# A change to a kernel

A Trainium2 kernel in raw Bass. Each change is traced through the code before it is run; then its result is given, and at the end why.

## The inputs

The reference program's inputs, by name, type and shape:

~~~text
x: float32 [16, 128, 128]
ctx_1024: float32 [16, 128, 128]
L0_attn_gamma1: float32 [128]
L0_attn_beta1: float32 [128]
L0_attn_wq: float32 [128, 16, 8]
L0_attn_wk: float32 [128, 16, 8]
L0_attn_wv: float32 [128, 16, 8]
L0_attn_wo: float32 [16, 8, 128]
L0_attn_w1: float32 [128, 512]
L0_attn_b1: float32 [512]
L0_attn_w2: float32 [512, 128]
L0_attn_b2: float32 [128]
L0_xattn_q_w: float32 [128, 128]
L0_xattn_q_b: float32 [128]
L0_xattn_kv_w: float32 [256, 128]
L0_xattn_kv_b: float32 [256]
L0_xattn_qn_w: float32 [8]
L0_xattn_qn_b: float32 [8]
L0_xattn_kn_w: float32 [8]
L0_xattn_kn_b: float32 [8]
L0_xattn_out_w: float32 [128, 128]
L0_xattn_out_b: float32 [128]
L0_ffn_W1: float32 [8, 128, 512]
L0_ffn_b1: float32 [8, 512]
L0_ffn_W2: float32 [8, 512, 128]
L0_ffn_b2: float32 [8, 128]
~~~

## The kernel

This version passes the check below. Parts that the changes do not touch are left out, as marked.

~~~python
from contextlib import ExitStack
import numpy as np
import concourse.bass as bass
from concourse import mybir
F32 = mybir.dt.float32
BF16 = mybir.dt.bfloat16
I32 = mybir.dt.int32
U32 = mybir.dt.uint32
ALU = mybir.AluOpType
ACT = mybir.ActivationFunctionType
AX = mybir.AxisListType
P = 128
B = 16
H = 16
HD = 8
GB = 4
G = B // GB
W = GB * P
NTOK = B * P
NF = 4
NE = 8
SLOTS = B + NE - 1
AHEAD = 2
EARLY = 4
REGION = P + NTOK
ROW = P + 4
STAB = 0.001
LN_EXP = "natural_log_exp_and_others"
# ... lines 29 to 38 left out
CONSTS = ("ident", "center", "mean8", "same_head", "rotate", "cos", "sin", "lower", "ones", "row0")
SMALL = 416
def constants():
# ... lines 42 to 48 left out
    scale = HD ** -0.5
# ... lines 50 to 72 left out
def decoder_layer(nc, x, ctx_in, attn_w, w1, w2, col_params, row_params, xw, eW1, eb1, eW2, eb2, consts, ones_row,
# ... lines 74 to 76 left out
    out_rows = out.rearrange("b s e -> (b s) e")
    with ExitStack() as ctx:
        def sb(name, shape, dt=F32):
            return ctx.enter_context(nc.sbuf_tensor(name, shape, dt))
        def sem(name):
            return ctx.enter_context(nc.semaphore(name))
        X = sb("X", [P, NTOK])
        N = sb("N", [P, NTOK])
        LNT = sb("LNT", [P, NTOK])
        QP = sb("QP", [P, NTOK])
        KP = sb("KP", [P, NTOK])
        V = sb("V", [P, NTOK])
        ADD = sb("ADD", [P, NTOK])
        CTX = sb("CTX", [P, NTOK])
        KVS = sb("KVS", [P, B, P + H])
        PART = sb("PART", [P, 2, 3, W], BF16)
# ... lines 93 to 112 left out
        XS = kpk_f[:, 0:(SLOTS + 1) * ROW].rearrange("p (s r) -> p s r", r=ROW)
        XST = qpk_f[:, 0:(SLOTS + 1) * P]
        HE = kpk_f[:, (SLOTS + 1) * ROW:(SLOTS + 1) * ROW + 2 * NF * P].rearrange("p (c t) -> p c t", c=2 * NF)
        XE = PART[:, :, :, :].rearrange("p a n w -> p (a n w)").bitcast(F32)[:, 0:EARLY * ROW].rearrange("p (s r) -> p s r", r=ROW)
        XET = qpk_f[:, (SLOTS + 1) * P:(SLOTS + 1) * P + EARLY * P]
        early_at = (SLOTS + 1) * ROW + 2 * NF * P
        HEE = [kpk_f[:, early_at + n * 2 * NF * P:early_at + (n + 1) * 2 * NF * P].rearrange("p (c t) -> p c t", c=2 * NF) for n in range(2)]
        RESE, OUTNE, XBSE = (qpk_f[:, 4096 + n * EARLY * P:4096 + (n + 1) * EARLY * P].rearrange("p (s e) -> p s e", e=P) for n in range(3))
        C = sb("C", [P, len(CONSTS) * P + SMALL])
# ... lines 122 to 127 left out
        slot_no = C[:, len(CONSTS) * P + 192:len(CONSTS) * P + 192 + SLOTS + 1]
        slot_end = C[:, len(CONSTS) * P + 224:len(CONSTS) * P + 224 + SLOTS + 1]
# ... lines 130 to 146 left out
        EB2P = LNT[:, 0:NE * P].rearrange("p (e d) -> p e d", e=NE)
# ... lines 148 to 155 left out
        rti = sb("rti", [P, 2, B], I32)
# ... lines 157 to 165 left out
        first = sb("first", [P, NE + 1])
        later = V[:, 3 * W:3 * W + (SLOTS + 1) * (NE - 1)].rearrange("p (t e) -> p t e", e=NE - 1)
        skipped = V[:, W:W + 2 * (SLOTS + 1) * (NE - 1)].rearrange("p (a t e) -> p a t e", a=2, e=NE - 1)
        skip = sb("skip", [P, 2, NE - 1])
        free = sb("free", [P, NE])
        slot_at = sb("slot_at", [P, 3, SLOTS + 1])
        cnti = sb("cnti", [P, NE + 1], I32)
        rowi = sb("rowi", [P, SLOTS + 1], I32)
        fill = XW[:, :, :].rearrange("p n e -> p (n e)")[:, 0:ROW]
        XC = ADD[:, 4 * P:5 * P]
# ... lines 176 to 186 stand in the diff
        slot_from = sb("slot_from", [P, SLOTS + 1])
        class_step = sb("class_step", [P, NE - 1])
        estE = sb("estE", [P, EARLY, 6])
        emvE = sb("emvE", [P, EARLY, 4])
        tokE = sb("tokE", [P, EARLY], U32)
        est = sb("est", [P, 6])
        emv = sb("emv", [P, 4])
        tok_next = sb("tok_next", [P, 1], U32)
        tok_u = sb("tok_u", [P, 1], U32)
        ps = ctx.enter_context(nc.psum_tensor("ps", [P, 8, W], F32))
# ... lines 197 to 267 left out
        s_rt = sem("s_rt"); s_rt_pool = sem("s_rt_pool")
        s_oh = sem("s_oh"); s_rank = sem("s_rank")
        s_ranked = sem("s_ranked"); s_pos = sem("s_pos"); s_cnt = sem("s_cnt")
        s_fillm = sem("s_fillm"); s_sort = sem("s_sort"); s_pad = sem("s_pad"); s_rows = sem("s_rows"); s_xs = [sem(f"s_xs{n}") for n in range(AHEAD + 1)]; s_landed = sem("s_landed"); s_xc = sem("s_xc")
        s_xsT = sem("s_xsT"); s_xst = sem("s_xst")
        s_sort_early = sem("s_sort_early"); s_early = sem("s_early"); s_xe = sem("s_xe");
        s_hE = sem("s_hE"); s_haE = sem("s_haE"); s_yE = sem("s_yE"); s_xbE = sem("s_xbE")
        s_emvE = sem("s_emvE"); s_outE = sem("s_outE")
        s_eb2 = sem("s_eb2")
        s_h = sem("s_h"); s_ha = sem("s_ha"); s_hb = sem("s_hb"); s_ye = sem("s_ye")
        s_xb = sem("s_xb"); s_res = sem("s_res"); s_est = sem("s_est"); s_emv = sem("s_emv")
        s_elv = sem("s_elv"); s_ers = sem("s_ers"); s_outn = sem("s_outn")
        s_next = sem("s_next"); s_out = sem("s_out")
        def registers(values, engine, low, high):
# ... lines 282 to 288 stand in the diff
            xv = x.rearrange("b s e -> s b e")
            for g in range(G):
                sp.dma_start(rows_of(X, g), xv[:, g * GB:(g + 1) * GB, :]).then_inc(ld_x[g], 16)
                if g == 0:
                    sp.dma_start(C[:, 0:2 * P], consts[:, 0:2 * P]).then_inc(ld_mats, 16)
            sp.dma_start(cols[:, 0:12], col_params).then_inc(ld_small, 16)
            sp.dma_start(CTX[:, :].rearrange("p (b e) -> p b e", b=B), ctx_in.rearrange("b s e -> s b e")).then_inc(ld_ctx, 16)
            sp.dma_start(WA[:, :, :], attn_w.rearrange("n e f -> e n f")).then_inc(ld_attn, 16)
            sp.dma_start(XW[:, :, :], xw.rearrange("n o i -> o n i")).then_inc(ld_xw, 16)
            sp.dma_start(C[:, 2 * P:], consts[:, 2 * P:]).then_inc(ld_const, 16)
            sp.dma_start(rows[:, :, :], row_params[None, :, :].to_broadcast([P, 3, P])).then_inc(ld_rows, 16)
            sp.dma_start(W1[:, :], w1).then_inc(ld_ffn, 16)
            sp.dma_start(W2[:, :, :], w2.rearrange("(c p) e -> p c e", p=P)).then_inc(ld_ffn, 16)
            for r in (KROWS, HALF + KROWS):
                sp.dma_start(KPK[r:r + 1, :, :], ones_row).then_inc(ld_ones, 16)
            def write_parts(t, g):
                for n in range(3):
                    sp.wait_ge((s_hi, s_mid, s_lo)[n][t], g + 1)
                    for m in [m for m, part in enumerate((TERMS_K, TERMS_Q)[t]) if part == n]:
                        sp.dma_start(packed_scr[t][:, :, m, :, cs(g)].rearrange("r d i s -> (r d) i s"), PART[:, g % 2, n, :]).then_inc(s_scr[t][g % 2], 16)
            def read_packed(t, g):
                sp.wait_ge(s_scr[t][g % 2], 16 * len(TERMS_K) * (g // 2 + 1))
                if t == 1 and g == 1:
                    sp.wait_ge(s_f2, 3)
                for r in range(2):
                    sp.dma_start((KPK, QPK)[t][HALF * r:HALF * r + KROWS, :, cs(g)],
                                 packed_scr[t][r].rearrange("d m i s -> (d m) i s")[:, :, cs(g)]).then_inc(s_pack[t][g], 16)
            sp.wait_ge(s_fillm, 2)
            sp.dma_start(sorted_scr.rearrange("(h r) c -> r h c", r=REGION)[0:P], fill[:, None, :].to_broadcast([P, NE, ROW])).then_inc(s_pad, 16)
# ... lines 318 to 322 left out
            sp.wait_ge(s_n8[0], G)
            sp.wait_ge(s_kc, G)
            sp.wait_ge(s_v2, G)
            sp.dma_start(EB1[:, :, :], eb1).then_inc(ld_exp, 16)
            sp.dma_start(EW1[:, :, :], eW1.rearrange("e d f -> d e f")).then_inc(ld_exp, 16)
# ... lines 328 to 330 left out
            sp.wait_ge(s_f2, G)
            eW2_rows = eW2.rearrange("e (c p) d -> p e c d", p=P)
            sp.dma_start(EW2[:, 0:NE // 2, :, :], eW2_rows[:, 0:NE // 2]).then_inc(ld_exp, 16)
            sp.wait_ge(s_early, 1)
            early = registers(early_rowi[0:1, :], mybir.EngineType.SP, 0, NTOK)
            sp.wait_ge(s_pad, 16)
            sp.wait_ge(s_sort_early, 16 * 2 * GB)
            for n in range(EARLY):
# ... lines 339 to 355 stand in the diff
            for n in range(SLOTS + 1 - AHEAD, SLOTS + 1):
                relay(n)
        @block.tensor
        def _(pe):
            mm = nc.tensor.matmul
            def transposes(bank, src, g, done, k=GB):
                for j in range(k):
                    last = nc.tensor.transpose(ps[:, bank, j * P:(j + 1) * P], blk(src, g * GB + j), K["ident"])
                last.then_inc(done, 1)
            def keep_clock(n, bank=7):
                for _ in range(n):
# ... lines 367 to 649 left out
            def project(g):
                pe.wait_ge(s_oTs, g + 1)
                pe.wait_ge(s_on, min(GB * (g + 1) + 1, B))
                for j in range(GB):
                    last = mm(ps[:, 4, j * P:(j + 1) * P], blk(QP, g * GB + j), XWT[:, 3, :], start=True, stop=True)
                last.then_inc(s_pr, 1)
# ... lines 656 to 680 left out
            for u in range(4 * B):
# ... lines 682 to 698 left out
                if r == 2 and b > GB and b % GB == 2:
                    project(b // GB - 1)
# ... lines 701 to 716 left out
            def early_transposes():
                pe.wait_ge(s_xe, 16 * EARLY)
                for n in range(EARLY):
                    last = nc.tensor.transpose(ps[:, 5, n * P:(n + 1) * P], XE[:, n, 0:P], K["ident"])
                last.then_inc(s_oT, 1)
            def early_up(n):
                for c in range(2 * NF):
                    if n >= 1 and c % 2 == 0:
                        pe.wait_ge(s_haE, NF * (n - 1) + c // 2 + 1)
                    last = mm(ps[:, c // 2, (c % 2) * P:(c % 2 + 1) * P], EW1[:, c // NF, (c % NF) * P:(c % NF + 1) * P],
# ... lines 727 to 744 stand in the diff
            early_up(0)
            early_up(1)
            early_down(0)
            pe.wait_ge(s_ranked, G - 1)
            ranks(G - 1)
# ... lines 750 to 759 stand in the diff
            for h in range(NE):
                if h == NE // 2 - 1:
                    pe.wait_ge(ld_exp2, 16)
                with pe.Fori(reg[h], reg[h + 1]) as t:
                    pe.wait_ge(s_xst, t + 1)
                    for c in range(2 * NF):
                        e = (h + c // NF) % NE
                        last = mm(ps[:, c // 2, (c % 2) * P:(c % 2 + 1) * P], EW1[:, e, (c % NF) * P:(c % NF + 1) * P],
                                  XST[:, bass.ds(t * P, P)], start=True, stop=True)
# ... lines 769 to 772 left out
                    pe.wait_ge(s_res, t + 1)
# ... lines 774 to 778 left out
                    last.then_inc(s_ye, 1)
        @block.scalar
        def _(act):
            A = nc.scalar.activation
            def inv_std(n, g, eps):
                act.wait_ge(s_mv, G * n + g + 1)
                b = slice(g * GB, (g + 1) * GB)
                A(lnv[:, n, b], mv[:, n, b, 1], ACT.Ln, bias=eps).then_inc(s_lnv, 1)
                act.wait_ge(s_lnv, G * n + g + 1)
                A(rstd[:, n, b], lnv[:, n, b], ACT.Exp, scale=-0.5).then_inc(s_rstd, 1)
            nc.scalar.preload_act_table_set(LN_EXP)
            for g in range(G):
                inv_std(0, g, 1e-6)
            def affine_T(n, g):
                act.wait_ge(s_nT, G * n + g + 1)
                A(LNT[:, cs(g)], ps[:, g % 2, :], ACT.Identity, bias=BETA, scale=GAMMA).then_inc(s_lnT[n], 1)
            def square(t, g, done_mm, bias):
                act.wait_ge(done_mm, g + 1)
                if t == 1:
                    A(V[:, cs(g)], ps[:, head_bank(t, g), :], ACT.Identity, bias=bias)
                A(SQ[t][:, cs(g)], ps[:, head_bank(t, g), :], ACT.Square, bias=bias).then_inc(s_sq[t], 1)
            def head_inv_std(t, g):
                act.wait_ge(s_var[t], g + 1)
                A(RS[t][:, cs(g)], ps[:, var_bank(t, g), :], ACT.Ln, bias=1e-6).then_inc(s_lv[t], 1)
                act.wait_ge(s_lv[t], g + 1)
                A(RS[t][:, cs(g)], RS[t][:, cs(g)], ACT.Exp, scale=-0.5).then_inc(s_rs[t], 1)
            def high_part(t, g):
# ... lines 806 to 810 left out
                nc.scalar.copy(PART[:, g % 2, 0, :], (KN, ADD)[t][:, cs(g)]).then_inc(s_hi[t], 1)
# ... lines 812 to 856 left out
            def gelu_rows(g):
                act.wait_ge(s_f2, g + 1)
                A(LNT[:, cs(g)], ps[:, 2 + g % 2, :], ACT.Gelu, bias=B2C).then_inc(s_g2, 1)
            for g in range(G + 1):
# ... lines 861 to 867 left out
                if g < G:
                    for c in range(NF):
# ... lines 870 to 872 left out
                        A(HT[g % 2][:, c, :], ps[:, 4 + c, :], ACT.Gelu, bias=B1C[:, c:c + 1]).then_inc(s_g1, 1)
# ... lines 874 to 883 left out
                if g == G:
                    nc.scalar.preload_act_table_set(LN_EXP)
# ... lines 886 to 891 left out
            nc.scalar.preload_act_table_set(LN_EXP)
            def negate_max(b):
# ... lines 894 to 896 left out
                A(NEGM[:, b % RING, :], ps[0:H, 7, 0:P], ACT.Copy, scale=-1.0).then_inc(s_negm, 1)
# ... lines 898 to 921 left out
            def inv_std_x2(g):
                act.wait_ge(s_y2, g + 1)
                b = slice(g * GB, (g + 1) * GB)
                A(lnv[:, 3, b], mv[:, 3, b, 1], ACT.Ln, bias=1e-5).then_inc(s_elv, 1)
                act.wait_ge(s_elv, g + 1)
                A(rstd[:, 3, b], lnv[:, 3, b], ACT.Exp, scale=-0.5).then_inc(s_ers, 1)
            for u in range(4 * B):
# ... lines 929 to 932 left out
                A(EXPS[:, u % 4, :], ps[:, 2 + u % 2, :], ACT.Exp).then_inc(s_exp, 1)
# ... lines 934 to 942 left out
                    negate_max(b + 2)
                if r == 2 and b >= 1:
                    copy_results(b - 1)
                if r == 3 and b > GB and b % GB == 1:
                    copy_oT(b // GB - 1)
                if r == 1 and b >= 2 * GB and b % GB == 0:
                    inv_std_x2(b // GB - 2)
# ... lines 950 to 955 stand in the diff
                    act.wait_ge(s_yE, n - 1)
                for k in range(NF):
                    act.wait_ge(s_hE, NF * n + k + 1)
# ... lines 959 to 984 stand in the diff
                    for k in range(2):
                        act.wait_ge(s_h, t * 4 + k + 1)
                        for c in (2 * k, 2 * k + 1):
# ... lines 988 to 997 stand in the diff
            n_st = [0]
            def mean_var(src, n, g, done):
                for j in range(GB):
                    b = g * GB + j
                    nc.vector.bn_stats(st[:, b, :], src(b)).then_inc(s_st, 1)
                    n_st[0] += 1
                for j in range(GB):
                    b = g * GB + j
                    dve.wait_ge(s_st, n_st[0] - GB + 1 + j)
                    last = nc.vector.bn_aggr(mv[:, n, b, :], st[:, b, :])
                last.then_inc(done, 1)
            def normalise(dst, src, n, g, ready, done):
                dve.wait_ge(ready, G * (n % 3) + g + 1)
                for j in range(GB):
                    b = g * GB + j
                    last = ts(dst(b), src(b), mv[:, n, b, 0:1], rstd[:, n, b:b + 1], ALU.subtract, ALU.mult)
                last.then_inc(done, 1)
            for g in range(G + 1):
                if g < G:
                    dve.wait_ge(ld_x[g], 16)
                    mean_var(lambda b: blk(X, b), 0, g, s_mv)
                if g >= 1:
                    normalise(lambda b: blk(N, b), lambda b: blk(X, b), 0, g - 1, s_rstd, s_norm)
            for g in range(G):
                dve.wait_ge(s_q, g + 1)
                ts(QP[:, cs(g)], ps[:, 2 + g % 2, :], 0.0, STAB, ALU.max, ALU.add).then_inc(s_qp, 1)
                dve.wait_ge(s_kv, g + 1)
                ts(KP[:, cs(g)].rearrange("p (n j e) -> p n j e", n=2, j=2), kv_rows(g)[:, :, :, 0, :], 0.0, STAB, ALU.max, ALU.add).then_inc(s_kp, 1)
            def head_norm(t, g, bias):
                dve.wait_ge(s_rs[t], g + 1)
                if t == 0:
                    stt(out=KN[:, cs(g)], in0=ps[:, head_bank(t, g), :], scalar=bias, in1=KS[:, cs(g)],
                        op0=ALU.add, op1=ALU.mult).then_inc(s_n8[t], 1)
                else:
                    tt(V[:, cs(g)], V[:, cs(g)], KP[:, cs(g)], ALU.mult).then_inc(s_n8[t], 1)
# ... lines 1033 to 1046 left out
            for g in range(G):
# ... lines 1048 to 1051 left out
                tt(o[:, :, :, 0:P], kvs_rows(g)[:, :, :, 0:P], K["same_head"][:, None, None, :].to_broadcast([P, 2, 2, P]), ALU.mult)
                tt(o[:, :, :, P:P + H], kvs_rows(g)[:, :, :, P:P + 1].to_broadcast([P, 2, 2, H]),
                   head_mask[:, None, None, :].to_broadcast([P, 2, 2, H]), ALU.mult).then_inc(s_kvsm, 1)
            head_norm(0, 0, KBC)
            for g in range(G):
# ... lines 1057 to 1063 left out
                for j in range(GB):
# ... lines 1065 to 1067 left out
                    last = tt(blk(KP, b).rearrange("p (h d) -> p h d", d=HD), o.rearrange("p (h d) -> p h d", d=HD),
                              RD[:, b, :][:, :, None].to_broadcast([P, H, HD]), ALU.mult)
                last.then_inc(s_att, 1)
            head_norm(0, 1, KBC)
            for g in range(G):
# ... lines 1073 to 1075 left out
                tt(ADD[:, cs(g)], ps[:, 2 + g % 2, :], X[:, cs(g)], ALU.add).then_inc(s_add, 1)
# ... lines 1077 to 1083 left out
            def first_sum(g):
                dve.wait_ge(s_yT, g + 1)
                dve.wait_ge(s_2x, g + 1)
                tt(LNT[:, cs(g)], ps[:, 2 + g % 2, :], X[:, cs(g)], ALU.add).then_inc(s_y, 1)
# ... lines 1088 to 1091 left out
            def times_sin(g):
                dve.wait_ge(s_rot, g + 1)
                tt(QP[:, cs(g)].rearrange("p (b s) -> p b s", b=GB), bank_rows(rot_bank(g)),
                   K["sin"][:, None, :].to_broadcast([P, GB, P]), ALU.mult).then_inc(s_t2, 1)
            def add_rotation(g):
# ... lines 1097 to 1100 left out
                tt(ADD[:, cs(g)], ADD[:, cs(g)], QP[:, cs(g)], ALU.add).then_inc(s_qh, 1)
# ... lines 1102 to 1112 left out
            def maxima(u):
# ... lines 1114 to 1119 left out
                nc.vector.tensor_reduce(M[:, b % RING, c:c + 4], bank_rows(u % 2), AX.X, ALU.max).then_inc(s_max, 1)
            def attention_rows(b):
# ... lines 1122 to 1125 left out
                tt(blk(KP, b).rearrange("p (j f a d) -> p f j a d", j=4, f=2, a=2), o[:, :, :, :, 0:HD],
                   RD[:, b, :].rearrange("p (f j a) -> p f j a", f=2, j=4)[:, :, :, :, None].to_broadcast([P, 2, 4, 2, HD]), ALU.mult).then_inc(s_on, 1)
            def add_x1(g):
                dve.wait_ge(s_pr, g + 1)
                dve.wait_ge(s_x1b, g + 1)
                tt(N[:, cs(g)], ps[:, 4, :], X[:, cs(g)], ALU.add).then_inc(s_y, 1)
                dve.wait_ge(s_y, G + g + 1)
            def row_stats(g, j):
                b = g * GB + j
                nc.vector.bn_stats(st[:, b, :], blk(N, b)).then_inc(s_st, 1)
                n_st[0] += 1
                if j == GB - 1:
                    dve.wait_ge(s_st, n_st[0])
                    for b in range(g * GB, (g + 1) * GB):
                        last = nc.vector.bn_aggr(mv[:, 3, b, :], st[:, b, :])
                    last.then_inc(s_y2, 1)
            def normalise_x2(g):
                normalise(lambda b: X2[:, b, 0:P], lambda b: blk(N, b), 3, g, s_ers, s_x2v)
            steps = [0]
            def step(ins):
                steps[0] += 1
                ins.then_inc(s_rt, 1)
                dve.wait_ge(s_rt, steps[0])
            def experts(g):
                bs = slice(g * GB, (g + 1) * GB)
                SUM, WHOLE = (rt[:, n, bs] for n in range(2))
                dve.wait_ge(s_ers, g + 1)
                step(tt(two[:, :, :], rows_of(N, g)[:, :, 0:2], mv[:, 3, bs, 0:1].to_broadcast([P, GB, 2]), ALU.subtract))
                step(tt(two[:, :, :], two[:, :, :], rstd[:, 3, bs][:, :, None].to_broadcast([P, GB, 2]), ALU.mult))
                step(tt(SUM, two[:, :, 0], two[:, :, 1], ALU.add))
                step(tt(above[:, :, :], SUM[:, :, None].to_broadcast([P, GB, 2 * BOUND]),
                        whole_at[:, None, :].to_broadcast([P, GB, 2 * BOUND]), ALU.is_ge))
                step(nc.vector.tensor_reduce(WHOLE, above[:, :, :], AX.X, ALU.add))
                step(tt(above[:, :, :].rearrange("p b (e m) -> p b e m", e=NE),
                        WHOLE[:, :, None, None].to_broadcast([P, GB, NE, 2 * BOUND // NE]),
                        same_expert[:, None, :, :].to_broadcast([P, GB, NE, 2 * BOUND // NE]), ALU.is_equal))
                step(nc.vector.tensor_reduce(OH[:, bs, :], above[:, :, :].rearrange("p b (e m) -> p b e m", e=NE), AX.X, ALU.add))
            def count_experts(g):
                dve.wait_ge(s_oh, g)
                for b in range(g * GB, (g + 1) * GB - 1):
                    step(tt(CUM[:, b + 1, :], CUM[:, b, :], OH[:, b, :], ALU.add))
# ... lines 1167 to 1169 left out
            def place(g):
                bs = slice(g * GB, (g + 1) * GB)
                HH = rt[:, 6, bs]
                dve.wait_ge(s_rank, g + 1)
                if g >= 1:
                    dve.wait_ge(s_pos, g)
                tt(rank[:, :, :], ps[:, 7, 0:GB * NE].rearrange("p (b e) -> p b e", e=NE), OH[:, bs, :],
                   ALU.mult).then_inc(s_ranked, 1)
                dve.wait_ge(s_ranked, g + 1)
                step(nc.vector.tensor_reduce(HH, rank[:, :, :], AX.X, ALU.add))
                nc.vector.tensor_copy(posu[:, bs], HH).then_inc(s_pos, 1)
            def early_table():
                nc.vector.memset(early_rows[:, :], 0.0)
                step(ts(early_end[:, :], ps[:, 7, (GB + 1) * NE:(GB + 1) * NE + 1], -float(P), None, ALU.add))
                step(ts(early_row[:, :], slot_end[:, 0:EARLY], early_end[:, 0:1], None, ALU.min))
                nc.vector.tensor_copy(early_rowi[:, :], early_row[:, :]).then_inc(s_early, 1)
                step(ts(early_whole[:, :], slot_end[:, 0:EARLY], early_end[:, 0:1], None, ALU.is_le))
# ... lines 1187 to 1195 left out
            for u in range(4 * B):
# ... lines 1197 to 1209 left out
                if u == 4 * (3 * GB + 3):
                    mean_var(lambda b: blk(N, b), 3, 2, s_y2)
                if u == 4 * 3 * GB:
                    place(0)
                if u == 4 * (3 * GB + 1) + 1:
                    experts(1)
                    count_experts(1)
                    normalise_x2(1)
# ... lines 1218 to 1231 stand in the diff
            place(G - 1)
            step(nc.vector.tensor_copy(free[:, :], ps[:, 7, GB * NE:(GB + 1) * NE]))
            step(ts(early_late[:, :], slot_end[:, 1:EARLY + 1], float(P), free[:, 0:1], ALU.add, ALU.is_le))
            step(tt(early_late[:, :], early_late[:, :], early_whole[:, :], ALU.mult))
# ... lines 1236 to 1242 stand in the diff
            tt(skip[:, 1, :], free[:, 1:NE], free[:, 0:NE - 1], ALU.subtract)
            step(nc.vector.tensor_reduce(cnt[:, 0, :], more[:, :, :], AX.X, ALU.add))
            nc.vector.memset(first[:, :], 0.0)
            step(ts(cnt[:, 0, :], cnt[:, 0, :], 1.0, None, ALU.add))
            stt(out=skip[:, 0, :], in0=cnt[:, 0, 0:NE - 1], scalar=-float(P), in1=class_step[:, :], op0=ALU.mult, op1=ALU.add)
# ... lines 1248 to 1312 stand in the diff
            nc.gpsimd.memset(V1[:, :, P:P + 1], 1.0).then_inc(s_v1, 1)
            nc.gpsimd.memset(VA[0][:, :], 0.0).then_inc(s_va1, 1)
            nc.gpsimd.memset(VA[1], 0.0).then_inc(s_va1, 1)
            pool.wait_ge(s_va1, 2)
            for n in range(2):
                for a in range(2):
                    c = 2 * a * (HD + 1) + HD
                    nc.gpsimd.memset(VAUG[n][:, :, :, c:c + 1], 1.0).then_inc(s_va1, 1)
# ... lines 1321 to 1323 left out
            def low(t, g, src, rest):
                pool.wait_ge(s_hi[t], g + 1)
                tt(rest[:, cs(g)], src[:, cs(g)], PART[:, g % 2, 0, :], ALU.subtract).then_inc(s_r1[t], 1)
                pool.wait_ge(s_mid[t], g + 1)
                tt(PART[:, g % 2, 2, :], rest[:, cs(g)], PART[:, g % 2, 1, :], ALU.subtract).then_inc(s_lo[t], 1)
            def key_parts(g):
                pool.wait_ge(s_n8[0], g + 1)
                ts(KN[:, cs(g)], KN[:, cs(g)], KNW, KNB, ALU.mult, ALU.add).then_inc(s_aff[0], 1)
# ... lines 1332 to 1334 left out
            for g in range(G):
                pool.wait_ge(s_add, g + 1)
                tt(X[:, cs(g)], X[:, cs(g)], ADD[:, cs(g)], ALU.add).then_inc(s_2x, 1)
            key_parts(2)
            key_parts(3)
            def x1_plus_bias(g):
                pool.wait_ge(s_norm, G * 2 + g + 1)
                tt(rows_of(X, g), rows_of(N, g), rows[:, 2, :][:, None, :].to_broadcast([P, GB, P]), ALU.add).then_inc(s_x1b, 1)
            def query_affine(g):
                pool.wait_ge(s_n8[1], g + 1)
                ts(V[:, cs(g)], V[:, cs(g)], QNW, QNB, ALU.mult, ALU.add).then_inc(s_aff[1], 1)
                pool.wait_ge(s_aff[1], g + 1)
                tt(rows_of(ADD, g), rows_of(V, g), K["cos"][:, None, :].to_broadcast([P, GB, P]), ALU.mult).then_inc(s_t1, 1)
# ... lines 1348 to 1350 left out
            low(1, 0, ADD, KP)
            query_affine(1)
            low(1, 1, ADD, KP)
            query_affine(2)
            query_affine(3)
            low(1, 2, ADD, KP)
            low(1, 3, ADD, KP)
# ... lines 1358 to 1362 left out
            nc.gpsimd.tensor_copy(X2[:, :, P:ROW], token_no[:, :, None].to_broadcast([P, B, ROW - P]))
            pool.wait_ge(s_qc, G)
            pool.dma_start(EB2, eb2[None, :, :].to_broadcast([P, NE, P])).then_inc(s_out, 16)
            pool.wait_ge(s_out, 16)
            tt(EB2P[:, 0:NE - 1, :], EB2[:, 0:NE - 1, :], EB2[:, 1:NE, :], ALU.add)
            tt(EB2P[:, NE - 1, :], EB2[:, NE - 1, :], EB2[:, 0, :], ALU.add).then_inc(s_eb2, 1)
            pool.wait_ge(s_eb2, 1)
            ts(EB2P[:, :, :], EB2P[:, :, :], 0.5, 1.0, ALU.mult, ALU.mult).then_inc(s_eb2, 1)
# ... lines 1371 to 1375 left out
            def normalise_rows(g):
                pool.wait_ge(s_ers, g + 1)
                for j in range(GB):
                    b = g * GB + j
                    last = ts(X2[:, b, 0:P], blk(N, b), mv[:, 3, b, 0:1], rstd[:, 3, b:b + 1], ALU.subtract, ALU.mult)
                last.then_inc(s_x2, 1)
            def route_first():
# ... lines 1383 to 1388 left out
                pool_step(ts(SIGN, SUM, 0.0, 2.0, ALU.is_ge, ALU.mult))
                pool_step(ts(SIGN, SIGN, -1.0, 1.0, ALU.add, ALU.mult))
                pool_step(tt(MAG, SUM, SIGN, ALU.mult))
                pool_step(nc.gpsimd.tensor_copy(whole, MAG))
                pool_step(nc.gpsimd.tensor_copy(NEAR, whole))
                pool_step(tt(UP, NEAR, MAG, ALU.subtract))
                pool_step(ts(UP, UP, 0.0, 1.0, ALU.is_gt, ALU.mult))
                pool_step(tt(NEAR, NEAR, UP, ALU.subtract))
                pool_step(tt(HH, NEAR, SIGN, ALU.mult))
                pool_step(ts(MAG, HH, 1.0 / NE, 4.0, ALU.mult, ALU.add))
                pool_step(nc.gpsimd.tensor_copy(whole, MAG))
                pool_step(nc.gpsimd.tensor_copy(NEAR, whole))
                pool_step(tt(MAG, MAG, NEAR, ALU.subtract))
                pool_step(ts(UP, MAG, 0.0, float(NE), ALU.is_lt, ALU.mult))
                pool_step(ts(MAG, MAG, float(NE), 1.0, ALU.mult, ALU.mult))
                pool_step(tt(HH, MAG, UP, ALU.add))
                pool_step(tt(OH[:, bs, :], HH[:, :, None].to_broadcast([P, GB, NE]), expert_no[:, None, :].to_broadcast([P, GB, NE]),
                             ALU.subtract))
                pool_step(ts(OH[:, bs, :], OH[:, bs, :], 0.0, 1.0, ALU.is_equal, ALU.mult))
# ... lines 1408 to 1413 left out
            def scatter(g):
                pool.wait_ge(s_pos, g + 1)
                pool.wait_ge((s_x2, s_x2v)[g % 2], g // 2 + 1)
                for b in range(g * GB, (g + 1) * GB):
                    if g == 0:
                        pool.wait_ge(s_sc, 50 + 2 * b)
                    pool.indirect_dma_start(sorted_scr, bass.IndirectOffsetOnAxis(ap=posu[:, b:b + 1], axis=0),
                                            X2[:, b, :], None).then_inc(s_sort_early if g < 2 else s_sort, 16)
            normalise_rows(0)
            route_first()
            scatter(0)
            scatter(1)
            normalise_rows(2)
            scatter(2)
            scatter(3)
# ... lines 1429 to 1439 stand in the diff
            nc.gpsimd.memset(tok_next[:, :], int(NO_TOKEN)).then_inc(s_next, 1)
            def slot_out(n):
                pool.wait_ge(s_cnt, 1)
                pool.wait_ge(s_outn, n)
# ... lines 1444 to 1451 stand in the diff
                with pool.Fori(reg[h], reg[h + 1]) as t:
                    pool.wait_ge(s_xsT, t + 1)
                    pool.wait_ge(s_res, t + 1)
# ... lines 1455 to 1463 stand in the diff
def kernel(**inputs):
    import numpy as _np
    import concourse.bacc as _bacc
    from concourse import mybir as _mybir
    from concourse.bass_utils import run_bass_kernel_spmd as _run
    nc = _bacc.Bacc("TRN2", target_bir_lowering=False, num_devices=1)
    arrays, args = {}, []
# ... lines 1471 to 1485 left out
    give("in_col_params_dram", _np.stack(
        [a["L0_attn_gamma1"], a["L0_attn_beta1"], a["L0_xattn_q_b"], kv_b[:P]]
        + [per_head(a[f"L0_xattn_{n}"]) for n in ("qn_w", "qn_b", "kn_w", "kn_b")]
        + list(a["L0_attn_b1"].reshape(NF, P)), 1))
    give("in_row_params_dram", _np.stack([a["L0_attn_b2"], kv_b[P:], a["L0_xattn_out_b"]]))
    kv_w = a["L0_xattn_kv_w"]
    place = _np.arange(H)
    head = 8 * (place % 4 // 2) + 2 * (place // 4) + place % 2
# ... lines 1494 to 1501 left out
    args.append(nc.dram_tensor("out_0_dram", (B, P, P), F32, kind="ExternalOutput").ap())
# ... lines 1503 to 1505 left out
~~~

## The check

Each version is built for the chip and then run in the instruction-level simulator with its race detector on. The run must end, and the outputs must be finite and agree with the reference within bounds. A version can fail by a data race, a semaphore race, a deadlock, NaN or inf, wrong values, a read of memory that it has not written, or a refusal by the build. The simulator fills memory that was never written with NaN and refuses most reads of bytes that still belong to an earlier tile.

## Change 1, to the kernel above

~~~diff
--- before.py
+++ after.py
@@ -176,11 +176,14 @@
         XBS = ADD[:, 0:P]
         RES = ADD[:, P:3 * P].rearrange("p (a e) -> p a e", a=2)
         OUTN = ADD[:, 3 * P:4 * P]
+        OUTL = ADD[:, 5 * P:6 * P]
         early_end = sb("early_end", [P, 1])
         early_row = sb("early_row", [P, EARLY])
         early_rowi = sb("early_rowi", [P, EARLY], I32)
         early_whole = sb("early_whole", [P, EARLY])
         early_late = sb("early_late", [P, EARLY])
+        first_row = sb("first_row", [P, 1])
+        first_rowi = sb("first_rowi", [P, 1], I32)
         early_skip = sb("early_skip", [P, EARLY])
         early_rows = sb("early_rows", [P, NE])
         free_late = sb("free_late", [P, NE])
@@ -282,7 +285,11 @@
             return nc.values_load_multi_w_load_instructions(
                 values, engines=[engine], min_val=low, max_val=high)[1]
         def first_slots(engine):
-            return registers(cnti[0:1, :], engine, 0, SLOTS)
+            return [0] + class_ends(engine, 1, NE + 1)
+        def class_ends(engine, a, b):
+            return list(registers(cnti[0:1, a:b], engine, 0, SLOTS))
+        def early_done(h):
+            return min(max(h - 1, 0), EARLY)
         block = ctx.enter_context(nc.Block())
         @block.sync
         def _(sp):
@@ -339,17 +346,19 @@
                 sp.dma_start(XE[:, n, :], sorted_scr[bass.ds(early[n], P), :]).then_inc(s_xe, 16)
             sp.wait_ge(s_pv, 4 * B)
             sp.dma_start(EW2[:, NE // 2:NE, :, :], eW2_rows[:, NE // 2:NE]).then_inc(ld_exp2, 16)
-            sp.wait_ge(s_rows, 1)
             def slot_rows(first, last):
                 return registers(rowi[0:1, first:last], mybir.EngineType.SP, 0, NE * REGION - P)
             def relay(n):
                 sp.wait_ge(s_xs[n % (AHEAD + 1)], 16 * (n // (AHEAD + 1) + 1))
                 sp.sem_inc(s_landed, 1)
-            row = slot_rows(0, 3)
+            sp.wait_ge(s_early, 3)
+            row = registers(first_rowi[0:1, :], mybir.EngineType.SP, 0, NE * REGION - P)
             sp.wait_ge(s_sort, 16 * 2 * GB)
             sp.wait_ge(s_sc, 4 * B)
             for n in range(SLOTS + 1):
-                at = row[n] if n < 3 else slot_rows(n, n + 1)[0]
+                if n == 1:
+                    sp.wait_ge(s_rows, 1)
+                at = row[0] if n == 0 else slot_rows(n, n + 1)[0]
                 sp.dma_start(XS[:, n, :], sorted_scr[bass.ds(at, P), :]).then_inc(s_xs[n % (AHEAD + 1)], 16)
                 if n >= AHEAD:
                     relay(n - AHEAD)
@@ -727,18 +736,21 @@
                               XET[:, n * P:(n + 1) * P], start=True, stop=True)
                     if c % 2 == 1:
                         last.then_inc(s_hE, 1)
+            reg = [0]
             def early_down(n):
                 for c in range(2 * NF):
                     if c % 2 == 0:
                         pe.wait_ge(s_haE, NF * n + c // 2 + 1)
                     last = mm(ps[:, 6, n * P:(n + 1) * P], HEE[n % 2][:, c, :], EW2[:, c // NF, c % NF, :],
                               start=(c == 0), stop=(c == 2 * NF - 1))
-                last.then_inc(s_yE, 1)
+                    if n >= EARLY - 2 and c % 2 == 1:
+                        reg.extend(class_ends(mybir.EngineType.PE, len(reg), len(reg) + 1))
+                last.then_inc(s_yE if n < EARLY - 1 else s_ye, 1)
+            early_transposes()
+            project(G - 1)
             pe.wait_ge(s_ranked, G - 2)
             pe.wait_ge(s_early, 1)
             ranks(G - 2)
-            early_transposes()
-            project(G - 1)
             pe.wait_ge(ld_exp, 16 * 3)
             pe.wait_ge(s_exp, 4 * B)
             pe.wait_ge(s_oTs, G + 1)
@@ -750,10 +762,9 @@
             early_up(2)
             early_down(1)
             early_up(3)
+            pe.wait_ge(s_cnt, 1)
             early_down(2)
             early_down(3)
-            pe.wait_ge(s_cnt, 1)
-            reg = first_slots(mybir.EngineType.PE)
             pe.wait_ge(s_on, B)
             pe.wait_ge(s_xc, 1)
             nc.tensor.transpose(ps[:, 5, 0:P], XC, K["ident"]).then_inc(s_xsT, 1)
@@ -950,6 +961,7 @@
                 if u == 4 * (3 * GB + 3) + 2:
                     inv_std_x2(2)
             copy_results(B - 1)
+            nc.scalar.preload_act_table_set(LN_EXP)
             copy_oT(G - 1)
             def early_relu(n):
                 if n >= 2:
@@ -959,26 +971,26 @@
                     for c in (2 * k, 2 * k + 1):
                         last = A(HEE[n % 2][:, c, :], ps[:, k, (c % 2) * P:(c % 2 + 1) * P], ACT.Relu, bias=EB1[:, c // NF, c % NF:c % NF + 1])
                     last.then_inc(s_haE, 1)
+                    if n == 0 and k == NF - 2:
+                        inv_std_x2(G - 1)
             act.wait_ge(s_oT, G + 1)
             nc.scalar.copy(XET, ps[:, 5, :]).then_inc(s_oTs, 1)
             act.wait_ge(ld_exp, 16 * 3)
-            early_relu(0)
-            inv_std_x2(G - 1)
-            for n in range(1, EARLY):
+            for n in range(EARLY):
                 early_relu(n)
-            nc.scalar.preload_act_table_set(LN_EXP)
             act.wait_ge(s_cnt, 1)
             reg = first_slots(mybir.EngineType.Activation)
             act.wait_ge(s_xsT, 1)
             nc.scalar.copy(XST[:, 0:P], ps[:, 5, 0:P]).then_inc(s_xst, 1)
-            act.wait_ge(s_emvE, 1)
-            A(emvE[:, :, 2], emvE[:, :, 1], ACT.Ln, bias=1e-5).then_inc(s_elv, 1)
-            act.wait_ge(s_elv, G + 1)
-            A(emvE[:, :, 3], emvE[:, :, 2], ACT.Exp, scale=-0.5).then_inc(s_ers, 1)
-            def slot_inv_std(t):
+            def early_inv_std(n):
+                act.wait_ge(s_emvE, n + 1)
+                A(emvE[:, n, 2:3], emvE[:, n, 1:2], ACT.Ln, bias=1e-5).then_inc(s_elv, 1)
+                act.wait_ge(s_elv, reg[n + 2] + G + n + 1)
+                A(emvE[:, n, 3:4], emvE[:, n, 2:3], ACT.Exp, scale=-0.5).then_inc(s_ers, 1)
+            def slot_inv_std(t, h):
                 act.wait_ge(s_emv, t + 1)
                 A(emv[:, 2:3], emv[:, 1:2], ACT.Ln, bias=1e-5).then_inc(s_elv, 1)
-                act.wait_ge(s_elv, t + G + 2)
+                act.wait_ge(s_elv, t + G + 1 + early_done(h))
                 A(emv[:, 3:4], emv[:, 2:3], ACT.Exp, scale=-0.5).then_inc(s_ers, 1)
             for h in range(NE):
                 with act.Fori(reg[h], reg[h + 1]) as t:
@@ -988,10 +1000,12 @@
                             last = A(HE[:, c, :], ps[:, k, (c % 2) * P:(c % 2 + 1) * P], ACT.Relu, bias=EB1[:, h, c:c + 1])
                         last.then_inc(s_ha, 1)
                         if k == 0:
-                            slot_inv_std(t)
+                            slot_inv_std(t, h)
                     act.wait_ge(s_xsT, t + 2)
                     nc.scalar.copy(XST[:, bass.ds((t + 1) * P, P)], ps[:, 5, 0:P]).then_inc(s_xst, 1)
-            slot_inv_std(reg[NE])
+                if 1 <= h <= EARLY:
+                    early_inv_std(h - 1)
+            slot_inv_std(reg[NE], NE)
         @block.vector
         def _(dve):
             ts, tt, stt = nc.vector.tensor_scalar, nc.vector.tensor_tensor, nc.vector.scalar_tensor_tensor
@@ -1218,14 +1232,13 @@
                 if u == 4 * (3 * GB + 2) + 1:
                     place(1)
                     early_table()
-                if u == 4 * B - 1:
-                    experts(2)
             attention_rows(B - 2)
             attention_rows(B - 1)
+            experts(2)
             count_experts(2)
-            place(G - 2)
             add_x1(G - 1)
             mean_var(lambda b: blk(N, b), 3, G - 1, s_y2)
+            place(G - 2)
             experts(G - 1)
             count_experts(G - 1)
             normalise_x2(G - 1)
@@ -1236,7 +1249,9 @@
             ts(early_skip[:, :], early_late[:, :], -NO_TOKEN, NO_TOKEN, ALU.mult, ALU.add).then_inc(s_early, 1)
             step(nc.vector.tensor_reduce(early_rows[:, 0:1], early_late[:, :], AX.X, ALU.add))
             step(ts(early_rows[:, 0:1], early_rows[:, 0:1], float(P), None, ALU.mult))
-            ts(slot_from[:, :], slot_end, early_rows[:, 0:1], None, ALU.add)
+            step(ts(slot_from[:, :], slot_end, early_rows[:, 0:1], None, ALU.add))
+            step(stt(out=first_row[:, :], in0=free[:, 0:1], scalar=-float(P), in1=slot_from[:, 0:1], op0=ALU.add, op1=ALU.min))
+            nc.vector.tensor_copy(first_rowi[:, :], first_row[:, :]).then_inc(s_early, 1)
             ts(class_step[:, :], early_rows[:, 0:NE - 1], -1.0, float(REGION), ALU.mult, ALU.add)
             step(tt(free_late[:, :], ps[:, 7, GB * NE:(GB + 1) * NE], early_rows[:, :], ALU.subtract))
             step(tt(more[:, :, :], free_late[:, :, None].to_broadcast([P, NE, B - 1]), thresholds, ALU.is_gt))
@@ -1248,65 +1263,84 @@
             step(tt(summed[:, :, :], cnt[:, 0, :][:, None, :].to_broadcast([P, NE, NE]), up_to, ALU.mult))
             step(nc.vector.tensor_reduce(first[:, 1:NE + 1], summed[:, :, :], AX.X, ALU.add))
             nc.vector.tensor_copy(cnti[:, :], first[:, :]).then_inc(s_cnt, 1)
-            step(tt(later[:, :, :], slot_no[:, :, None].to_broadcast([P, SLOTS + 1, NE - 1]),
-                    first[:, 1:NE][:, None, :].to_broadcast([P, SLOTS + 1, NE - 1]), ALU.is_ge))
+            reg = [0]
+            def next_class_end(n):
+                for _ in range(n):
+                    reg.extend(class_ends(mybir.EngineType.DVE, len(reg), len(reg) + 1))
+            tt(later[:, :, :], slot_no[:, :, None].to_broadcast([P, SLOTS + 1, NE - 1]),
+               first[:, 1:NE][:, None, :].to_broadcast([P, SLOTS + 1, NE - 1]), ALU.is_ge).then_inc(s_rt, 1)
+            steps[0] += 1
+            dve.wait_ge(s_cnt, 1)
+            next_class_end(1)
+            dve.wait_ge(s_rt, steps[0])
             for a in range(2):
-                step(tt(skipped[:, a], later[:, :, :], skip[:, a, :][:, None, :].to_broadcast([P, SLOTS + 1, NE - 1]), ALU.mult))
+                last = tt(skipped[:, a], later[:, :, :], skip[:, a, :][:, None, :].to_broadcast([P, SLOTS + 1, NE - 1]), ALU.mult)
+            last.then_inc(s_rt, 1)
+            steps[0] += 1
+            next_class_end(2)
+            dve.wait_ge(s_rt, steps[0])
             for a in range(2):
-                step(nc.vector.tensor_reduce(slot_at[:, a, :], skipped[:, a], AX.X, ALU.add))
-            step(tt(slot_at[:, 0, :], slot_at[:, 0, :], slot_from[:, :], ALU.add))
+                last = nc.vector.tensor_reduce(slot_at[:, a, :], skipped[:, a], AX.X, ALU.add)
+            last.then_inc(s_rt, 1)
+            steps[0] += 1
+            next_class_end(2)
+            dve.wait_ge(s_rt, steps[0])
+            tt(slot_at[:, 0, :], slot_at[:, 0, :], slot_from[:, :], ALU.add)
             step(ts(slot_at[:, 1, :], slot_at[:, 1, :], free[:, 0:1], -float(P), ALU.add, ALU.add))
             step(tt(slot_at[:, 2, :], slot_at[:, 0, :], slot_at[:, 1, :], ALU.min))
             nc.vector.tensor_copy(rowi[:, :], slot_at[:, 2, :]).then_inc(s_rows, 1)
+            next_class_end(NE - 5)
             def row_to_transpose(t):
                 dve.wait_ge(s_landed, t + 1)
                 dve.wait_ge(s_xsT, t)
                 nc.vector.tensor_copy(XC, XS[:, bass.ds(t, 1), 0:P].rearrange("p a e -> p (a e)")).then_inc(s_xc, 1)
             dve.wait_ge(ld_exp, 16 * 3)
-            dve.wait_ge(s_cnt, 1)
-            nc.vector.memset(RES[:, 0, :], 0.0).then_inc(s_res, 1)
-            nc.vector.memset(emv[:, :], 0.0).then_inc(s_emv, 1)
-            reg = first_slots(mybir.EngineType.DVE)
             dve.wait_ge(s_landed, 1)
             nc.vector.tensor_copy(XC, XS[:, 0, 0:P]).then_inc(s_xc, 1)
-            dve.wait_ge(s_yE, EARLY)
-            dve.wait_ge(s_xbE, 1)
-            step(stt(out=RESE, in0=ps[:, 6, :].rearrange("p (s e) -> p s e", e=P), scalar=0.5, in1=XBSE, op0=ALU.mult, op1=ALU.add))
-            for n in range(EARLY):
-                last = nc.vector.bn_stats(estE[:, n, :], RESE[:, n, :])
-            step(last)
-            for n in range(EARLY):
-                last = nc.vector.bn_aggr(emvE[:, n, 0:2], estE[:, n, :])
-            last.then_inc(s_emvE, 1)
-            dve.wait_ge(s_ers, G + 1)
-            for n in range(EARLY):
-                last = ts(OUTNE[:, n, :], RESE[:, n, :], emvE[:, n, 0:1], emvE[:, n, 3:4], ALU.subtract, ALU.mult)
-            last.then_inc(s_emvE, 1)
-            def slot_norm(t):
-                dve.wait_ge(s_ers, t + G + 2)
-                dve.wait_ge(s_out, t * 16 + 16)
-                dve.wait_ge(s_next, t + 1)
-                nc.vector.tensor_copy(tok_u[:, :], tok_next[:, :])
-                ts(OUTN[:, :], RES[:, 0, :], emv[:, 0:1], emv[:, 3:4], ALU.subtract, ALU.mult).then_inc(s_outn, 1)
+            def early_sum(n):
+                dve.wait_ge(s_ye, 1)
+                dve.wait_ge(s_xbE, n + 3)
+                step(stt(out=RESE[:, n, :], in0=ps[:, 6, n * P:(n + 1) * P], scalar=0.5, in1=XBSE[:, n, :], op0=ALU.mult, op1=ALU.add))
+                step(nc.vector.bn_stats(estE[:, n, :], RESE[:, n, :]))
+                nc.vector.bn_aggr(emvE[:, n, 0:2], estE[:, n, :]).then_inc(s_emvE, 1)
+            def early_norm(n):
+                dve.wait_ge(s_emvE, EARLY)
+                dve.wait_ge(s_ers, reg[n + 2] + G + n + 1)
+                ts(OUTNE[:, n, :], RESE[:, n, :], emvE[:, n, 0:1], emvE[:, n, 3:4], ALU.subtract, ALU.mult).then_inc(s_emvE, 1)
+            def slot_sum(t):
+                dve.wait_ge(s_ye, t + 1)
+                dve.wait_ge(s_xb, t + 1)
+                stt(out=RES[:, 0, :], in0=ps[:, 4, 0:P], scalar=0.5, in1=XBS[:, :], op0=ALU.mult, op1=ALU.add).then_inc(s_res, 1)
+                dve.wait_ge(s_res, t + 1)
+                nc.vector.bn_stats(est[:, :], RES[:, 0, :]).then_inc(s_est, 1)
+                dve.wait_ge(s_cnt, 1)
+                dve.wait_ge(s_est, t + 1)
+                nc.vector.bn_aggr(emv[:, 0:2], est[:, :]).then_inc(s_emv, 1)
+            def slot_norm(t, h):
+                dve.wait_ge(s_ers, t + G + 1 + early_done(h))
+                if h < NE:
+                    dve.wait_ge(s_out, t * 16 + 16)
+                    dve.wait_ge(s_next, t + 1)
+                    nc.vector.tensor_copy(tok_u[:, :], tok_next[:, :])
+                ts(OUTN if h < NE else OUTL, RES[:, 0, :], emv[:, 0:1], emv[:, 3:4], ALU.subtract, ALU.mult).then_inc(s_outn, 1)
+                if h < NE:
+                    dve.wait_ge(s_outn, t + 1)
             for h in range(NE):
                 with dve.Fori(reg[h], reg[h + 1]) as t:
+                    slot_sum(t)
                     row_to_transpose(t + 1)
                     for k in range(2):
                         dve.wait_ge(s_h, t * 4 + k + 3)
                         for c in (2 * k, 2 * k + 1):
                             last = ts(HE[:, NF + c, :], ps[:, 2 + k, (c % 2) * P:(c % 2 + 1) * P], EB1[:, (h + 1) % NE, c:c + 1], 0.0, ALU.add, ALU.max)
                         last.then_inc(s_hb, 1)
-                    slot_norm(t)
-                    dve.wait_ge(s_ye, t + 1)
-                    dve.wait_ge(s_xb, t + 1)
-                    dve.wait_ge(s_outn, t + 1)
-                    stt(out=RES[:, 0, :], in0=ps[:, 4, 0:P], scalar=0.5, in1=XBS[:, :], op0=ALU.mult, op1=ALU.add).then_inc(s_res, 1)
-                    dve.wait_ge(s_res, t + 2)
-                    nc.vector.bn_stats(est[:, :], RES[:, 0, :]).then_inc(s_est, 1)
-                    dve.wait_ge(s_cnt, 1)
-                    dve.wait_ge(s_est, t + 1)
-                    nc.vector.bn_aggr(emv[:, 0:2], est[:, :]).then_inc(s_emv, 1)
-            slot_norm(reg[NE])
+                    slot_norm(t, h)
+                if h < EARLY:
+                    early_sum(h)
+                if EARLY - 1 <= h < NE - 1:
+                    early_norm(h - EARLY + 1)
+            slot_sum(reg[NE])
+            slot_norm(reg[NE], NE)
         @block.gpsimd
         def _(pool):
             ts, tt = nc.gpsimd.tensor_scalar, nc.gpsimd.tensor_tensor
@@ -1429,11 +1463,14 @@
             pool.wait_ge(s_eb2, 2)
             pool.wait_ge(s_xe, 16 * EARLY)
             pool.wait_ge(s_sc, 4 * B)
-            tt(XBSE, XE[:, :, 0:P], EB2P[:, 0, :][:, None, :].to_broadcast([P, EARLY, P]), ALU.add).then_inc(s_xbE, 1)
+            def early_input(n):
+                tt(XBSE[:, n, :], XE[:, n, 0:P], EB2P[:, 0, :], ALU.add).then_inc(s_xbE, 1)
             pool.wait_ge(s_early, 2)
             tt(early_skip[:, :], XE[:, :, P], early_skip[:, :], ALU.add).then_inc(s_xbE, 1)
-            pool.wait_ge(s_xbE, 2)
+            pool.wait_ge(s_xbE, 1)
             nc.gpsimd.tensor_copy(tokE[:, :], early_skip[:, :]).then_inc(s_xbE, 1)
+            early_input(0)
+            nc.gpsimd.memset(XBS, 0.0).then_inc(s_xb, 1)
             pool.wait_ge(s_cnt, 1)
             last_row = pool.to_reg(NTOK - 1)
             reg = first_slots(mybir.EngineType.Pool)
@@ -1444,8 +1481,8 @@
                 pool.indirect_dma_start(out_rows, bass.IndirectOffsetOnAxis(ap=tok_u[:, 0:1], axis=0),
                                         OUTN[:, :], None, bounds_check=last_row, oob_is_err=False).then_inc(s_out, 16)
             def early_out(n):
-                pool.wait_ge(s_xbE, 3)
-                pool.wait_ge(s_emvE, 2)
+                pool.wait_ge(s_xbE, 2)
+                pool.wait_ge(s_emvE, EARLY + n + 1)
                 pool.indirect_dma_start(out_rows, bass.IndirectOffsetOnAxis(ap=tokE[:, n:n + 1], axis=0),
                                         OUTNE[:, n, :], None, bounds_check=last_row, oob_is_err=False).then_inc(s_outE, 16)
             for h in range(NE):
@@ -1455,9 +1492,18 @@
                     tt(XBS[:, :], XS[:, bass.ds(t, 1), 0:P].rearrange("p a e -> p (a e)"), EB2P[:, h, :], ALU.add).then_inc(s_xb, 1)
                     slot_out(t + 1)
                     nc.gpsimd.tensor_copy(tok_next[:, :], XS[:, bass.ds(t, 1), P:P + 1].rearrange("p a e -> p (a e)")).then_inc(s_next, 1)
-                if h < EARLY:
-                    early_out(h)
-            slot_out(pool.to_reg(reg[NE] + 1))
+                if h < EARLY - 1:
+                    early_input(h + 1)
+                if EARLY - 1 <= h < NE - 1:
+                    early_out(h - EARLY + 1)
+            n = pool.to_reg(reg[NE] + 1)
+            landed = pool.to_reg(reg[NE] * 16 + 16)
+            pool.wait_ge(s_cnt, 1)
+            pool.wait_ge(s_next, n)
+            pool.wait_ge(s_outn, n)
+            pool.wait_ge(s_out, landed)
+            pool.indirect_dma_start(out_rows, bass.IndirectOffsetOnAxis(ap=tok_next[:, 0:1], axis=0),
+                                    OUTL, None, bounds_check=last_row, oob_is_err=False).then_inc(s_out, 16)
             pool.wait_ge(s_cnt, 1)
             pool.wait_ge(s_out, reg[NE] * 16 + 32)
             pool.wait_ge(s_outE, 16 * EARLY)
~~~

### Trace

1. Hunks, in order.
 - Names: `OUTL` = ADD[:, 5P:6P]; new `first_row`, `first_rowi` (4 bytes per partition each).
 - `first_slots` becomes `[0] + class_ends(engine, 1, NE + 1)`; `early_done` added.
 - SP: slot 0's row comes from `first_rowi` after s_early 3; s_rows is waited at n == 1.
 - PE: `early_transposes` and `project(G-1)` move before `ranks(G-2)`. Class ends load inside `early_down(2)` and `early_down(3)`. The last early inc goes to s_ye.
 - ACT: preload moved; `inv_std_x2(3)` inside `early_relu(0)`; early inverse std per slot; s_elv thresholds.
 - DVE: `experts(2)` and `place(2)` moved; `first_rowi`; class ends loaded in pieces; `early_sum`, `early_norm`, `slot_sum`, `slot_norm`; no RES or emv memset.
 - Pool: `early_input(n)`, XBS memset, s_xbE and s_emvE thresholds, last output from OUTL with tok_next.

2. Is slot 0's row unchanged? The full formula gives slot_at[0] = skipped sum + slot_from and slot_at[1] = skipped sum + free0 - 128, then the min. `cnt` is raised by 1, so first[1] >= 1 and slot number 0 (named `slot_no`, whose constant is not printed) is not in a later class. Both skipped sums are then 0. The new `stt` computes min(free0 - 128, slot_from[0]), the same value. `slot_from` is now in a `step`, `free` was stepped earlier, and `first_rowi` raises s_early to 3 (1 in `early_table`, 2 at `early_skip`). SP waits 3. The sort waits (s_sort, s_sc, earlier s_sort_early and s_pad) still precede the DMA. Value and order hold.

3. Class end lists. DVE: `reg=[0]`, then 1+2+2+(NE-5=3) = 8 loads of cnti[0:1, k:k+1], length 9. The first follows `dve.wait_ge(s_cnt, 1)`. PE: `early_down(2)` and `(3)` each add 4, length 9, after `pe.wait_ge(s_cnt, 1)`. Does s_cnt need anything PE does later? It needs ranks(3), issued after `early_down(0)`, hence earlier. Closed.

4. DVE table steps. `later` increments s_rt and the matching `dve.wait_ge(s_rt, steps[0])` precedes its readers. The pair of `skipped` writes and the pair of reduces increment on the last one only; the Trainium skill (PSUM page) calls VectorE's queue strict FIFO, and the wait on the second stands after both. The `slot_at[0]` add has no inc, but the following `ts` on slot_at[1] is stepped before the min. No stale read.

5. PE reorder. Can project(3) before ranks(2) deadlock? project(3) needs s_oTs 4 and s_on 16. ACT reaches `copy_oT(3)` without ranks(2); DVE reaches `attention_rows(15)` without ranks(2). DVE then runs experts(2), count_experts(2), add_x1(3) (s_pr 4, met), mean_var(3) and place(2), which waits s_rank 3; PE issues ranks(2) after project. ranks(2) waits s_ranked 2 and s_early 1, both earlier. ranks(3) waits s_ranked 3 from place(2). No cycle.

6. Does bank 5 lose a guard, since early_transposes no longer follows ranks(2)? The last group's oT transposes must already be issued on PE, because project(3) waits for their copy. They need the rows of `attention_rows(15)`, so the results have been read by then. Their own bank is in left-out lines, but the old ranks(2) did not wait on `copy_oT(3)` by any printed line, so that guard is not what moved. Bank 4 is guarded by s_on in `project`. early_transposes itself waits s_xe 64, which depends on scatters 0 and 1 only. Nothing printed is exposed.

7. ACT early phase. `inv_std_x2(3)` runs after k=2 of relu(0) and waits s_y2 4 from mean_var(3), which needs only project(3). early_up(1) at c=6 waits s_haE 4, from relu(0) k=3 after it. Relu sits in every set as filler and Ln/Exp in the preloaded set. Closed.

8. s_elv and s_ers. Before class h ACT has made G + t + min(max(h-1,0),4) increments at trip t.
 - h=0, t=0: Ln makes s_elv 5; wait 0+4+1+0 = 5.
 - After h=1, early_inv_std(0): previous total 4+reg[2]; wait reg[2]+4+0+1.
 - Class 2: early_done 1, wait t+6; total after Ln 4+t+1+1.
 - Final: reg[8]+4+1+4.
 DVE's `slot_norm` and `early_norm` use the same sums. Exact.

9. Main pipeline, trip 0. s_ye is 1 from `early_down(3)`, s_xb is 1 from the XBS memset, which Pool issues before waiting s_cnt. slot_sum(0) reads ps[:, 4, 0:P]: who wrote it? project(3), finite, so RES is fully written and finite without its memset. s_res becomes 1; PE's `pe.wait_ge(s_res, t + 1)` lets down(0) write bank 4 after the read. Pool trip 0 waits s_res 1 before overwriting XBS, making s_xb 2. emv[0:2] is written before ACT reads it. The result goes out with tok_u = NO_TOKEN, dropped by `bounds_check`.
 Trip 1: s_ye 2 = down(0), s_xb 2 = XBS of slot 0, s_res 2. Tok_next holds slot 0's token (s_next 2), s_out 32 after the first output. Correct pairing.

10. Is trip t circular? slot_sum(t) needs down(t-1), whose hidden halves come from ACT and DVE in trip t-1. ACT's `slot_inv_std(t)` after k=0 needs only slot_sum(t). PE's transpose of t+1 needs row_to_transpose(t+1), after slot_sum(t). Pool's slot_out(t+1) needs s_outn t+1 from slot_norm(t). Acyclic. RES and emv are overwritten at trip t+1 only after `dve.wait_ge(s_outn, t + 1)`.

11. Early results. s_xbE: skip 1, tokE 2, input(0) 3, input(n) n+3; DVE waits n+3, early_out waits 2. early_sum(n) follows class n, input(n) follows class n-1 on Pool. early_sum(0) reads bank 6 after s_ye 1; matmuls complete in program order per the Trainium skill's TensorE page, so all four columns are final. s_emvE reaches 4 after h=3; early_norm(n) makes 5+n, and early_out waits 5+n after class n+3 on both engines. early_norm(0) after h=3 needs early_inv_std(0), which ACT issues after h=1. A class without tokens still makes one trip, since `cnt` is raised by 1, so the order holds.
 s_yE: early_relu(2) needs 1, early_relu(3) needs 2; three increments remain. Closed.

12. Drain. slot_sum(reg[8]) needs s_ye and s_xb reg[8]+1: each has 1 + reg[8]. slot_norm with h=NE writes OUTL, untouched by the outstanding OUTN DMA. Pool waits s_next n and s_outn n with n = reg[8]+1, and s_out 16*reg[8]+16 (EB2's 16 plus the loop's). Its DMA makes 16*reg[8]+32, the final wait. tok_next is not rewritten afterwards. s_outE collects 64. All match.

13. Legality. GpSimd touches only SBUF; each `stt` has one PSUM input. OUTL's and XBS's ADD columns were last printed in use by query work before the scores. Whether a left-out name aliases ADD[5P:6P], or scratch such as `more` lies under XS slot 0, cannot be seen.

14. Weighing: no mismatch or cycle was found. The riskiest new access is slot_sum(t) reading bank 4 and XBS one trip later; s_ye and s_xb primed to 1 and `pe.wait_ge(s_res, t + 1)` close it. The remaining doubt is the earlier slot 0 DMA and the earlier bank 5 transposes against left-out lines. The forecast is a pass.

Verdict before the run: it passes the check (chance of passing: 82 in 100).

### Result

The version passed the check.

## Why change 1 passed

A near version failed with a data race:

~~~text
RaceCondition: Single-core race (core 0)
WRITE(out_0_dram) without proper synchronization with prior op WRITE(out_0_dram) that updates s_out to 272, but this WRITE only waited on s_out >= 256. Both are SDMA packets (numbered per (queue, engine) ring, over the whole run, in the order their producers registered them): prior is packet #36 on SWDGE queue 0 (qPoolDynamic) engine 9; current is packet #37 on SWDGE queue 0 (qPoolDynamic) engine 0: different SDMA engines of one queue, and nothing but a waited semaphore orders packets across engines. Remedy: wait the earlier DMA's semaphore before issuing the later one, or keep every packet of [cut]
[cut]
~~~

From that version to this one:

~~~diff
--- before.py
+++ after.py
@@ -1498,7 +1498,9 @@
                     early_out(h - EARLY + 1)
             n = pool.to_reg(reg[NE] + 1)
+            landed = pool.to_reg(reg[NE] * 16 + 16)
             pool.wait_ge(s_cnt, 1)
             pool.wait_ge(s_next, n)
             pool.wait_ge(s_outn, n)
+            pool.wait_ge(s_out, landed)
             pool.indirect_dma_start(out_rows, bass.IndirectOffsetOnAxis(ap=tok_next[:, 0:1], axis=0),
                                     OUTL, None, bounds_check=last_row, oob_is_err=False).then_inc(s_out, 16)
~~~

The easiest place to break was Pool's last output. It follows the loop's output with no loop trip between them, and both write `out_rows`. In the loop, DVE's `dve.wait_ge(s_out, t * 16 + 16)` covers the previous output, and its `s_outn` passes that order to Pool. After the loop, `if h < NE:` skips that wait, because `OUTL` is a separate buffer. What remains through DVE is the last trip's wait.

The near version's message gives the numbers. The prior write raises `s_out` to 272, and the current one had only waited for 256. EB2's load gives 16 and each trip 16, so 272 means `reg[NE]` is 16. The last trip, t = 15, waits 15 * 16 + 16 = 256. The line added here, `pool.wait_ge(s_out, landed)`, uses `reg[NE] * 16 + 16` = 272, exactly the missing increment.

The rule comes from the message, and the Trainium skill's DMA page agrees: nothing orders DMAs across engines except a waited completion semaphore. The final `pool.wait_ge(s_out, reg[NE] * 16 + 32)` comes after the last write, so it cannot order the pair. Whether a chip would give a wrong result is not run.

The trace in hindsight. The forecast was right. Step 12 decided it: it sets the wait at 16*reg[8]+16, which is 272 for 16 slots, and counts EB2's 16 plus the loop's. Step 14 ranked the bank 4 and XBS reads as riskiest and did not name this write pair.

Step 6, "depends on scatters 0 and 1 only", is false: SP also waits `s_early` 1 and `s_pad` 16 before those loads. Step 7, "needs only project(3)", is false: `add_x1(3)` also waits `s_x1b` 4, and `experts(2)` and `count_experts(2)` ahead of it on DVE wait `s_ers` 3 and `s_oh` 2. Step 13, "each `stt` has one PSUM input", is false as worded: the new `stt` for `first_row` reads `free` and `slot_from`, both in SBUF. The limit of at most one PSUM input still holds.

Steps 6 and 13 rested partly on left-out lines. The pass settles the bank 5 and slot 0 doubts for the simulator only.

To carry over. When the last trip's output gets its own buffer and drops the buffer-reuse wait, check whether that wait also ordered two DMA writes to the same DRAM tensor, and recount the semaphore value the last write needs.
